# A change to a kernel

A Trainium2 kernel in raw Bass. Each change is traced through the code before it is run; then its result is given, and at the end why.

## The reference

~~~python
import numpy as np
import jax
import jax.numpy as jnp
def _softmax(x, axis=-1):
    return jax.nn.softmax(x, axis=axis)
def _gelu(x):
    return jax.nn.gelu(x, approximate=True)
def _silu(x):
    return jax.nn.silu(x)
def _sigmoid(x):
    return jax.nn.sigmoid(x)
def _layernorm(x, axis=-1, eps=1e-05):
    m = jnp.mean(x, axis=axis, keepdims=True)
    v = jnp.var(x, axis=axis, keepdims=True)
    return (x - m) / jnp.sqrt(v + eps)
def _scatter_add(tgt, idx, src, axis=0):
    return tgt.at[idx].add(src)
def _segment_sum(src, seg, n):
    return jax.ops.segment_sum(src, seg, n)
kernel_name = 'mk_adj_preln_d1_adj_r2_1dba7e'
def setup_inputs(seed: int=0):
    np.random.seed(seed)
    _w = jnp.asarray
    def _rec_inputs():
        import jax
        import jax.numpy as jnp
        _gk = jax.random.key(seed)
        x = -0.0002928 + 1 * jax.random.normal(jax.random.fold_in(_gk, 1), (4096, 256), jnp.float32)
        _a = jax.random.bernoulli(jax.random.fold_in(_gk, 2), 0.000488281, (4096, 4096))
        _a = jnp.logical_or(_a, jnp.swapaxes(_a, -1, -2))
        _a = jnp.logical_or(_a, jnp.eye(4096, dtype=bool))
        _af = _a.astype(jnp.float32)
        _af = _af * jax.random.uniform(jax.random.fold_in(_gk, 3), (4096, 4096), jnp.float32, 0.05, 1)
        adj = _af
        return (x, adj)
    x, adj = _rec_inputs()
    def _L0_gnn_setup():
        import jax, jax.numpy as jnp
        import numpy as np
        N = 4096
        DIN = 256
        DOUT = 256
        key = jax.random.key(seed)
        k1, k2, k3 = jax.random.split(key, 3)
        x = jax.random.normal(k1, (N, DIN), dtype=jnp.float32)
        adj = jax.random.uniform(k2, (N, N), dtype=jnp.float32)
        W = jax.random.normal(k3, (DIN, DOUT), dtype=jnp.float32) * (1.0 / np.sqrt(DIN))
        b = jnp.zeros((DOUT,), dtype=jnp.float32)
        return {'x': x, 'adj': adj, 'W': W, 'b': b}
    _L0_gnn_all = _L0_gnn_setup()
    _L0_gnn_in = {k: v for k, v in _L0_gnn_all.items() if k in ('W', 'b')}
    del _L0_gnn_all
    return {'x': x, 'adj': adj, 'L0_gnn_W': _L0_gnn_in['W'], 'L0_gnn_b': _L0_gnn_in['b']}
def reference(x, adj, L0_gnn_W, L0_gnn_b):
    import jax
    import jax.numpy as jnp
    def _L0_gnn_ref(x, adj, W, b):
        import jax, jax.numpy as jnp
        import numpy as np
        N = 4096
        DIN = 256
        DOUT = 256
        rowsum = adj.sum(axis=1)
        d_inv_sqrt = jnp.where(rowsum > 0, rowsum ** (-0.5), 0.0)
        normalized_adj = d_inv_sqrt[:, None] * adj * d_inv_sqrt[None, :]
        support = normalized_adj @ x
        out = support @ W + b
        return jax.nn.relu(out)
    h = jnp.maximum(_layernorm(x, axis=-1), 0.0)
    x = x + _L0_gnn_ref(h, adj, L0_gnn_W, L0_gnn_b)
    return x
_drawn_inputs = setup_inputs
def setup_inputs(seed=0):
    import zlib
    import numpy as np
    out = dict(_drawn_inputs(seed))
    spreads = {'L0_gnn_b': (0.0, 0.1)}
    factors = {}
    for name, (base, spread) in spreads.items():
        noise = np.random.default_rng([zlib.crc32(name.encode()), seed]).standard_normal(out[name].shape)
        drawn = base * np.exp(spread * noise) if base else spread * noise
        out[name] = jnp.asarray(drawn.astype(out[name].dtype))
    for name, factor in factors.items():
        out[name] = (out[name] * factor).astype(out[name].dtype)
    return out
~~~

## The kernel

This version passes the check below.

~~~python
from contextlib import ExitStack
import numpy as np
import concourse.bass as bass
from concourse import mybir
ALU = mybir.AluOpType
ACT = mybir.ActivationFunctionType
F32 = mybir.dt.float32
F32R = mybir.dt.float32r
P = 128
DMA = 16
EPS = 1e-5
TINY = float(np.finfo(np.float32).tiny)
PW = 512
BW = PW // P
SLOT = 4
WIDTHS = [2] * 14 + [4]
NP = 8
NB = 32
STEPS = len(WIDTHS)
LAST = STEPS - 1
FIRST = [sum(WIDTHS[:k]) for k in range(STEPS)]
NARROW = [w == 2 for w in WIDTHS]
RAW = 7
NC = NB // BW
EARLY = 6
HELD = 2
WARM = 20
def panel_order(k):
    return list(range(HELD, NP)) + list(range(HELD)) if k in (0, LAST) else list(range(NP))
def slot_table():
    table = []
    for k, width in enumerate(WIDTHS):
        n = SLOT // width
        order = panel_order(k)
        for q in range(NP // n):
            table.append((k, q, order[q * n:(q + 1) * n]))
    return table
SLOTS = slot_table()
BASE = [next(g for g, slot in enumerate(SLOTS) if slot[0] == k) for k in range(STEPS)]
def nat_table():
    table, m = [], EARLY
    for g in range(len(SLOTS)):
        end = min(EARLY + 2 + g + max(0, g - 20) // 8, 2 * NB)
        table.append(range(m, end))
        m = end
    return table
NATS = nat_table()
def summed_in(j):
    return next((g for g in range(len(SLOTS)) if 2 * j + 1 in NATS[g]), 0)
def scale_slots():
    table = {}
    for g, (k, q, _) in enumerate(SLOTS):
        for m in NATS[g]:
            if m % 2 and m // 2 >= RAW * BW:
                last = BASE[LAST] - 1
                table.setdefault(min(g + 2, last), []).append(m // 2)
    return table
MADE = scale_slots()
def slot_done(g):
    k, q, panels = SLOTS[g]
    return NP * k + (q + 1) * len(panels) if g >= 0 else 0
def pieces(g):
    return sum(2 if NARROW[k] else 1 for k, _, _ in SLOTS[:g + 1]) if g >= 0 else 0
def at_least(eng, sem, value):
    if value > 0:
        eng.wait_ge(sem, value)
def build(nc, x, x_t, adj, adj_t, w, b, d_dram, out):
    N, D = adj.shape[0], w.shape[0]
    FD = D // P
    HALF = N // 2
    LN = 5
    LA = 4
    RING = 3
    ROT = 2
    LX = 4
    adj_rows = adj.rearrange("(p j) (c k) -> j c p k", p=P, k=HALF)
    with ExitStack() as ctx:
        def sb(name, shape, dt=F32):
            return ctx.enter_context(nc.sbuf_tensor(name, shape, dt))
        def ps(name, shape):
            return ctx.enter_context(nc.psum_tensor(name, shape, F32))
        def sem(name):
            return ctx.enter_context(nc.semaphore(name))
        w_sb = sb("w_sb", [P, FD, D])
        b_sb = sb("b_sb", [P, FD])
        ident = sb("ident", [P, P])
        minus_half = sb("minus_half", [P, BW])
        stats = sb("stats", [P, NB, 6])
        mean2 = sb("mean2", [P, BW])
        mean_dif = sb("mean_dif", [P, BW])
        mean_dif2 = sb("mean_dif2", [P, BW])
        m2 = sb("m2", [P, BW])
        m2_eps = sb("m2_eps", [P, BW])
        var = sb("var", [P, BW])
        minus_mean = sb("minus_mean", [P, NB])
        rstd = sb("rstd", [P, NB])
        part = sb("part", [P, NB, 2])
        row_sum = sb("row_sum", [P, NB])
        row_safe = sb("row_safe", [P, NB])
        row_pos = sb("row_pos", [P, NB])
        row_pow = sb("row_pow", [P, NB])
        d = sb("d", [P, NB])
        s = sb("s", [P, NB])
        G = sb("G", [P, NB, 2, D], F32R)
        acc = sb("acc", [P, NP - HELD, FD, PW])
        nat = [sb(f"nat{e}", [P, HALF]) for e in range(LN)]
        at = [sb(f"at{e}", [P, SLOT, PW]) for e in range(LA)]
        hi = [sb(f"hi{e}", [P, SLOT, PW], F32R) for e in range(RING)]
        lo = [sb(f"lo{e}", [P, SLOT, PW], F32R) for e in range(RING)]
        turned = [sb(f"turned{e}", [P, BW * D]) for e in range(2)]
        def hT(c):
            return turned[c % 2][:, :].rearrange("p (f r) -> p f r", r=PW)
        def hW(c):
            return turned[c % 2][:, :].rearrange("p (t f) -> p t f", f=D)
        def h(c):
            if c < NP - HELD:
                flat = acc[:, c, :, :].rearrange("p f r -> p (f r)")
            else:
                e = c - (NP - HELD)
                flat = at[LA - 1][:, 2 * e:2 * e + 2, :].rearrange("p a k -> p (a k)")
            return flat.rearrange("p (t f) -> p t f", f=D)
        def d_row(i):
            n = HALF // PW
            return nat[i // n][:, i % n * PW:(i % n + 1) * PW]
        def x_out(pos):
            e = pos % LX
            flat = nat[2][:, e * BW * D:(e + 1) * BW * D] if e < 2 else turned[e - 2][:, :]
            return flat.rearrange("p (f r) -> p f r", r=PW)
        def total(pos):
            return acc[:, pos % (NP - HELD), :, :]
        held = [ps(f"held{e}", [P, FD, PW]) for e in range(HELD)]
        moved = [ps(f"moved{e}", [P, FD, PW]) for e in range(ROT)]
        x_landed = [sem(f"x_landed{e}") for e in range(NC)]
        w_landed = sem("w_landed")
        b_landed = sem("b_landed")
        nat_landed = [sem(f"nat_landed{e}") for e in range(LN)]
        at_landed = [sem(f"at_landed{e}") for e in range(LA)]
        d_saved = sem("d_saved")
        d_row_landed = [sem(f"d_row_landed{e}") for e in range(2)]
        x_out_landed = [sem(f"x_out_landed{e}") for e in range(LX)]
        consts_made = sem("consts_made")
        x_first = sem("x_first")
        mean_first = sem("mean_first")
        stats_made = sem("stats_made")
        mean_ready = sem("mean_ready")
        rstd_ready = sem("rstd_ready")
        h_ready = sem("h_ready")
        half_turned = sem("half_turned")
        half_hT_ready = sem("half_hT_ready")
        h_turned = sem("h_turned")
        hT_ready = sem("hT_ready")
        hW_done = sem("hW_done")
        hW_ready = sem("hW_ready")
        raw_hi_made = sem("raw_hi_made")
        raw_ready = sem("raw_ready")
        nat_summed = sem("nat_summed")
        s_ready = sem("s_ready")
        G_hi_made = sem("G_hi_made")
        G_ready = sem("G_ready")
        hi_ready = sem("hi_ready")
        lo_ready = sem("lo_ready")
        panel_done = sem("panel_done")
        half_done = sem("half_done")
        taken = sem("taken")
        scaled = sem("scaled")
        rectified = sem("rectified")
        out_ready = sem("out_ready")
        stored = [sem(f"stored{e}") for e in range(LX)]
        pool_step = sem("pool_step")
        uses = {}
        over = [None] * ROT
        def use(key, pair, signal, count):
            uses[key] = (pair, over[pair])
            over[pair] = (signal, count)
        for c in range(NC):
            use(("turn", c), c % ROT, hT_ready, c + 1)
        gathered = 0
        for k in range(STEPS):
            for pos, i in enumerate(panel_order(k)):
                if i >= HELD:
                    use(("panel", k, i), gathered % ROT, taken, gathered + 1)
                    gathered += 1
        def pair_of(key):
            return moved[uses[key][0]]
        def chunk_product(c):
            return held[c % HELD]
        def G_count(j):
            return j - RAW * BW + 1
        block = ctx.enter_context(nc.Block())
        @block.sync
        def _(sp):
            def load_x(c):
                sp.dma_start(h(c), x[c]).then_inc(x_landed[c], DMA)
            def save_d():
                sp.wait_ge(s_ready, NB)
                sp.dma_start(d_dram, d[:, :]).then_inc(d_saved, DMA)
            def spread_d():
                sp.wait_ge(d_saved, DMA)
                row = d_dram.rearrange("p j -> (p j)").rearrange("(o r) -> o r", o=1)
                for e in range(2):
                    half = row[:, e * HALF:(e + 1) * HALF]
                    sp.dma_start(nat[e][:, :], half.to_broadcast([P, HALF])).then_inc(d_row_landed[e], DMA)
            def load_nat(m):
                at_least(sp, nat_summed, m - LN + 1)
                sp.dma_start(nat[m % LN][:, :], adj_rows[m // 2, m % 2]).then_inc(nat_landed[m % LN], DMA)
            def load_slot(g):
                if g == LA - 1:
                    sp.wait_ge(h_turned, NC)
                at_least(sp, lo_ready, pieces(g - LA))
                sp.dma_start(at[g % LA][:, :, :], adj_t[g]).then_inc(at_landed[g % LA], DMA)
            half = BW // 2
            sp.dma_start(h(0)[:, 0:half, :], x[0][:, 0:half, :]).then_inc(x_first, DMA)
            sp.dma_start(w_sb[:, :, :], w.rearrange("(f p) n -> p f n", p=P)).then_inc(w_landed, DMA)
            sp.dma_start(h(0)[:, half:BW, :], x[0][:, half:BW, :]).then_inc(x_landed[0], DMA)
            load_x(1)
            for c in range(2, NC):
                load_x(c)
                if c < 7:
                    load_nat(c - 2)
            load_slot(0)
            load_nat(EARLY - 1)
            load_slot(1)
            sp.dma_start(b_sb[:, :], b).then_inc(b_landed, DMA)
            order = panel_order(LAST)
            for g, (k, q, _) in enumerate(SLOTS):
                if k == LAST and q == 1:
                    sp.wait_ge(nat_summed, 2 * NB)
                    sp.wait_ge(G_ready, G_count(NB - 1))
                    for pos in range(LX):
                        sp.dma_start(x_out(pos), x_t[order[pos]]).then_inc(x_out_landed[pos], DMA)
                if g == BASE[LAST]:
                    spread_d()
                for m in NATS[g]:
                    load_nat(m)
                if g == 0:
                    load_slot(2)
                if g + 3 < len(SLOTS):
                    load_slot(g + 3)
                if g == BASE[LAST] - 1:
                    save_d()
            for pos in range(NP - 1):
                sp.wait_ge(out_ready, pos + 1)
                sp.dma_start(out[order[pos]], x_out(pos)).then_inc(stored[pos % LX], DMA)
                if pos + LX < NP:
                    sp.wait_ge(stored[pos % LX], DMA * (pos // LX + 1))
                    sp.dma_start(x_out(pos), x_t[order[pos + LX]]).then_inc(x_out_landed[pos % LX], DMA)
            for f in range(FD):
                sp.wait_ge(out_ready, NP + f)
                sp.dma_start(out[order[NP - 1], :, f, :],
                             x_out(NP - 1)[:, f, :]).then_inc(stored[(NP - 1) % LX], DMA)
            for e in range(LX):
                pieces_stored = len(range(e, NP, LX)) + (FD - 1 if e == (NP - 1) % LX else 0)
                sp.wait_ge(stored[e], DMA * pieces_stored)
        @block.scalar
        def _(act):
            def sum_nat(m):
                act.wait_ge(nat_landed[m % LN], DMA * (m // LN + 1))
                nc.scalar.activation(nat[m % LN][:, :], nat[m % LN][:, :], ACT.Copy,
                                     accum_out=part[:, m // 2, m % 2:m % 2 + 1]).then_inc(nat_summed, 1)
            def round_slot(g):
                k = SLOTS[g][0]
                act.wait_ge(at_landed[g % LA], DMA * (g // LA + 1))
                at_least(act, panel_done, slot_done(g - RING))
                if not NARROW[k]:
                    nc.scalar.copy(hi[g % RING][:, :, :], at[g % LA][:, :, :]).then_inc(hi_ready, 1)
                    return
                for c in range(2):
                    j = FIRST[k] + c
                    act.wait_ge(s_ready, j + 1)
                    nc.scalar.activation(hi[g % RING][:, 2 * c:2 * c + 2, :], at[g % LA][:, 2 * c:2 * c + 2, :],
                                         ACT.Copy, scale=s[:, j:j + 1]).then_inc(hi_ready, 1)
            def take_turned(c):
                act.wait_ge(h_turned, c + 1)
                at_least(act, hW_done, c - 1)
                nc.scalar.copy(hT(c), pair_of(("turn", c))[:, :, :]).then_inc(hT_ready, 1)
            def take_first_half():
                act.wait_ge(half_turned, 1)
                columns = slice(0, PW // 2)
                nc.scalar.copy(hT(0)[:, :, columns],
                               pair_of(("turn", 0))[:, :, columns]).then_inc(half_hT_ready, 1)
            def take_second_half():
                act.wait_ge(h_turned, 1)
                columns = slice(PW // 2, PW)
                nc.scalar.copy(hT(0)[:, :, columns],
                               pair_of(("turn", 0))[:, :, columns]).then_inc(hT_ready, 1)
            def round_raw(c):
                act.wait_ge(hW_done, c + 1)
                nc.scalar.copy(G[:, BW * c:BW * (c + 1), 0, :],
                               chunk_product(c)[:, :, :].rearrange("p a (t f) -> p (a t) f", f=D)
                               ).then_inc(raw_hi_made, 1)
            def take_product(c):
                act.wait_ge(hW_done, c + 1)
                nc.scalar.copy(hW(c), chunk_product(c)[:, :, :].rearrange("p a (t f) -> p (a t) f", f=D)
                               ).then_inc(hW_ready, 1)
            def rectify(pos, f):
                act.wait_ge(scaled, FD * pos + f + 1)
                nc.scalar.activation(total(pos)[:, f, :], total(pos)[:, f, :], ACT.Relu,
                                     bias=b_sb[:, f:f + 1]).then_inc(rectified, 1)
            take_first_half()
            take_second_half()
            sum_nat(0)
            take_turned(1)
            for c in range(6):
                round_raw(c)
                take_turned(c + 2)
                if c < EARLY - 1:
                    sum_nat(c + 1)
            round_slot(0)
            round_raw(6)
            round_slot(1)
            take_product(7)
            for g, (k, q, _) in enumerate(SLOTS):
                if g + 2 < len(SLOTS):
                    round_slot(g + 2)
                for m in NATS[g]:
                    sum_nat(m)
                if k == LAST:
                    if q == 0:
                        act.wait_ge(b_landed, DMA)
                    else:
                        for f in range(FD):
                            rectify(q - 1, f)
            for f in range(FD):
                rectify(NP - 1, f)
        @block.gpsimd
        def _(pool):
            step = [0]
            def then(ins):
                step[0] += 1
                ins.then_inc(pool_step, 1)
                pool.wait_ge(pool_step, step[0])
            then(nc.gpsimd.memset(minus_half[:, :], -0.5))
            then(nc.gpsimd.memset(ident[:, :], 0.0))
            nc.gpsimd.affine_select(out=ident[:, :], in_=ident[:, :], compare_op=ALU.not_equal, fill=1.0,
                                    base=0, pattern=[[-1, P]], channel_multiplier=1).then_inc(consts_made, 1)
            def mean_of(c, first=0):
                tiles = slice(c * BW + first, (c + 1) * BW)
                pool.wait_ge(stats_made, BW * (c + 1))
                then(nc.gpsimd.tensor_tensor(out=mean2[:, first:BW], in0=stats[:, tiles, 1], in1=stats[:, tiles, 4],
                                             op=ALU.add))
                nc.gpsimd.tensor_scalar(minus_mean[:, tiles], mean2[:, first:BW], -0.5, None,
                                        ALU.mult).then_inc(mean_ready, 1)
                pool.wait_ge(mean_ready, c + 1)
            def mean_of_first():
                pool.wait_ge(stats_made, BW // 2)
                then(nc.gpsimd.tensor_tensor(out=mean2[:, 0:BW // 2], in0=stats[:, 0:BW // 2, 1],
                                             in1=stats[:, 0:BW // 2, 4], op=ALU.add))
                nc.gpsimd.tensor_scalar(minus_mean[:, 0:BW // 2], mean2[:, 0:BW // 2], -0.5, None,
                                        ALU.mult).then_inc(mean_first, 1)
            def rstd_of(c):
                tiles = slice(c * BW, (c + 1) * BW)
                then(nc.gpsimd.tensor_tensor(out=mean_dif[:, :], in0=stats[:, tiles, 1], in1=stats[:, tiles, 4],
                                             op=ALU.subtract))
                then(nc.gpsimd.tensor_tensor(out=m2[:, :], in0=stats[:, tiles, 2], in1=stats[:, tiles, 5],
                                             op=ALU.add))
                then(nc.gpsimd.tensor_tensor(out=mean_dif2[:, :], in0=mean_dif[:, :], in1=mean_dif[:, :],
                                             op=ALU.mult))
                then(nc.gpsimd.tensor_scalar(m2_eps[:, :], m2[:, :], 1.0 / D, EPS, ALU.mult, ALU.add))
                then(nc.gpsimd.tensor_scalar(mean_dif2[:, :], mean_dif2[:, :], 0.25, None, ALU.mult))
                then(nc.gpsimd.tensor_tensor(out=var[:, :], in0=mean_dif2[:, :], in1=m2_eps[:, :], op=ALU.add))
                nc.gpsimd.tensor_tensor(out=rstd[:, tiles], in0=var[:, :], in1=minus_half[:, :],
                                        op=ALU.pow).then_inc(rstd_ready, 1)
            def scale_of(j):
                one = slice(j, j + 1)
                pool.wait_ge(nat_summed, 2 * (j + 1))
                then(nc.gpsimd.tensor_tensor(out=row_sum[:, one], in0=part[:, j, 0:1], in1=part[:, j, 1:2],
                                             op=ALU.add))
                nc.gpsimd.tensor_scalar(row_pos[:, one], row_sum[:, one], 0.0, None, ALU.is_gt)
                then(nc.gpsimd.tensor_scalar(row_safe[:, one], row_sum[:, one], TINY, None, ALU.max))
                then(nc.gpsimd.tensor_tensor(out=row_pow[:, one], in0=row_safe[:, one], in1=minus_half[:, 0:1],
                                             op=ALU.pow))
                then(nc.gpsimd.tensor_tensor(out=d[:, one], in0=row_pow[:, one], in1=row_pos[:, one], op=ALU.mult))
                pool.wait_ge(rstd_ready, j // BW + 1)
                nc.gpsimd.tensor_tensor(out=s[:, one], in0=d[:, one], in1=rstd[:, one],
                                        op=ALU.mult).then_inc(s_ready, 1)
            mean_of_first()
            mean_of(0, BW // 2)
            mean_of(1)
            mean_of(2)
            mean_of(3)
            rstd_of(0)
            mean_of(4)
            scale_of(0)
            mean_of(5)
            rstd_of(1)
            mean_of(6)
            scale_of(1)
            mean_of(7)
            for j in range(2, NB):
                scale_of(j)
                if j < NC:
                    rstd_of(j)
        @block.vector
        def _(dve):
            def take_stats(c, tiles=range(BW)):
                for t in tiles:
                    if c == 0 and t == 0:
                        dve.wait_ge(x_first, DMA)
                    if t == (BW // 2 if c == 0 else 0):
                        dve.wait_ge(x_landed[c], DMA)
                    nc.vector.bn_stats(stats[:, c * BW + t, :], h(c)[:, t, :]).then_inc(stats_made, 1)
            def centre(c, tiles=range(BW)):
                for t in tiles:
                    j = BW * c + t
                    if c == 0 and t == 0:
                        dve.wait_ge(mean_first, 1)
                    if t == (BW // 2 if c == 0 else 0):
                        dve.wait_ge(mean_ready, c + 1)
                    nc.vector.tensor_scalar(h(c)[:, t, :], h(c)[:, t, :], minus_mean[:, j:j + 1], 0.0,
                                            ALU.add, ALU.max).then_inc(h_ready, 1)
            def rest_of_raw(c):
                dve.wait_ge(raw_hi_made, c + 1)
                tiles = slice(BW * c, BW * (c + 1))
                nc.vector.tensor_tensor(out=G[:, tiles, 1, :],
                                        in0=chunk_product(c)[:, :, :].rearrange("p a (t f) -> p (a t) f", f=D),
                                        in1=G[:, tiles, 0, :].bitcast(F32), op=ALU.subtract).then_inc(raw_ready, 1)
            def make_G(j):
                c = j // BW
                own = hW(c)[:, j % BW, :]
                dve.wait_ge(hW_ready, c - RAW + 1)
                dve.wait_ge(s_ready, j + 1)
                nc.vector.tensor_scalar(G[:, j, 0, :], own, s[:, j:j + 1], None, ALU.mult).then_inc(G_hi_made, 1)
                dve.wait_ge(G_hi_made, G_count(j))
                nc.vector.scalar_tensor_tensor(out=G[:, j, 1, :], in0=own, scalar=s[:, j:j + 1],
                                               in1=G[:, j, 0, :].bitcast(F32), op0=ALU.mult,
                                               op1=ALU.subtract).then_inc(G_ready, 1)
            def subtract(g, c=0):
                k = SLOTS[g][0]
                dve.wait_ge(hi_ready, pieces(g - 1) + c + 1)
                at_least(dve, panel_done, slot_done(g - RING))
                if NARROW[k]:
                    j = FIRST[k] + c
                    tiles = slice(2 * c, 2 * c + 2)
                    nc.vector.scalar_tensor_tensor(out=lo[g % RING][:, tiles, :], in0=at[g % LA][:, tiles, :],
                                                   scalar=s[:, j:j + 1], in1=hi[g % RING][:, tiles, :].bitcast(F32),
                                                   op0=ALU.mult, op1=ALU.subtract).then_inc(lo_ready, 1)
                else:
                    nc.vector.tensor_tensor(out=lo[g % RING][:, :, :], in0=at[g % LA][:, :, :],
                                            in1=hi[g % RING][:, :, :].bitcast(F32),
                                            op=ALU.subtract).then_inc(lo_ready, 1)
            def gather(k, pos):
                i = panel_order(k)[pos]
                if i < HELD:
                    return
                dve.wait_ge(panel_done, NP * k + pos + 1)
                own = acc[:, i - HELD, :, :]
                pair = pair_of(("panel", k, i))
                if k == 0:
                    nc.vector.tensor_copy(own, pair[:, :, :]).then_inc(taken, 1)
                else:
                    dve.wait_ge(taken, (NP - HELD) * (k - 1) + i - HELD + 1)
                    nc.vector.tensor_tensor(out=own, in0=pair[:, :, :], in1=own, op=ALU.add).then_inc(taken, 1)
            def scale_rows(pos):
                i = panel_order(LAST)[pos]
                dve.wait_ge(d_row_landed[i * PW // HALF], DMA)
                if i < HELD:
                    dve.wait_ge(out_ready, pos - (NP - HELD) + 1)
                    if pos < NP - 1:
                        dve.wait_ge(panel_done, NP * LAST + pos + 1)
                else:
                    dve.wait_ge(taken, (NP - HELD) * LAST + i - HELD + 1)
                for f in range(FD):
                    if pos == NP - 1:
                        dve.wait_ge(half_done, f + 1)
                    whole = held[i][:, f, :] if i < HELD else total(pos)[:, f, :]
                    nc.vector.tensor_tensor(out=total(pos)[:, f, :], in0=whole, in1=d_row(i),
                                            op=ALU.mult).then_inc(scaled, 1)
            def add_x(pos):
                dve.wait_ge(rectified, FD * (pos + 1))
                dve.wait_ge(x_out_landed[pos % LX], DMA * (pos // LX + 1))
                nc.vector.tensor_tensor(out=x_out(pos), in0=total(pos), in1=x_out(pos),
                                        op=ALU.add).then_inc(out_ready, 1)
            def add_last_x(f):
                pos = NP - 1
                dve.wait_ge(rectified, FD * pos + f + 1)
                dve.wait_ge(x_out_landed[pos % LX], DMA * (pos // LX + 1))
                nc.vector.tensor_tensor(out=x_out(pos)[:, f, :], in0=total(pos)[:, f, :], in1=x_out(pos)[:, f, :],
                                        op=ALU.add).then_inc(out_ready, 1)
            for half in (range(BW // 2), range(BW // 2, BW)):
                take_stats(0, half)
                centre(0, half)
            take_stats(1)
            centre(1)
            take_stats(2)
            centre(2)
            for c in range(3, NC):
                take_stats(c)
                rest_of_raw(c - 3)
                centre(c)
            rest_of_raw(5)
            for c in range(2):
                subtract(0, c)
            for c in range(2):
                subtract(1, c)
            for g, (k, q, panels) in enumerate(SLOTS):
                if NARROW[k] and NARROW[SLOTS[g + 2][0]]:
                    for p in range(2):
                        gather(k, 2 * q + p)
                        subtract(g + 2, p)
                elif NARROW[k]:
                    for p in range(2):
                        gather(k, 2 * q + p)
                    subtract(g + 2)
                elif g + 2 < len(SLOTS):
                    subtract(g + 2)
                if g == 0:
                    rest_of_raw(6)
                for j in MADE.get(g, ()):
                    make_G(j)
                if k == LAST:
                    if q >= 1:
                        add_x(q - 1)
                    gather(k, q)
                    scale_rows(q)
            for f in range(FD):
                add_last_x(f)
        @block.tensor
        def _(pe):
            def pair_free(key):
                if uses[key][1] is not None:
                    signal, count = uses[key][1]
                    pe.wait_ge(signal, count)
            def turn(c, tiles=range(BW)):
                key = ("turn", c)
                pair_free(key)
                for t in tiles:
                    pe.wait_ge(h_ready, BW * c + t + 1)
                    for f in range(FD):
                        mm = nc.tensor.transpose(pair_of(key)[:, f, t * P:(t + 1) * P],
                                                 h(c)[:, t, f * P:(f + 1) * P], ident[:, :])
                mm.then_inc(h_turned if tiles[-1] == BW - 1 else half_turned, 1)
            def project(c, halves=range(2)):
                half = BW // 2
                at_least(pe, raw_ready, c - 1)
                if halves[-1] == 1:
                    pe.wait_ge(hT_ready, c + 1)
                else:
                    pe.wait_ge(half_hT_ready, 1)
                for a in halves:
                    for t in range(half):
                        tile = half * a + t
                        for f in range(FD):
                            mm = nc.tensor.matmul(chunk_product(c)[:, a, t * D:(t + 1) * D],
                                                  hT(c)[:, f, tile * P:(tile + 1) * P], w_sb[:, f, :],
                                                  start=(f == 0), stop=(f == FD - 1))
                if halves[-1] == 1:
                    mm.then_inc(hW_done, 1)
            def multiply(k, pos, i, g, p):
                if i < HELD:
                    into = held[i]
                    if k == 0:
                        if i == 0:
                            pe.wait_ge(raw_ready, RAW)
                        else:
                            pe.wait_ge(hW_ready, 1)
                else:
                    into = pair_of(("panel", k, i))
                    pair_free(("panel", k, i))
                n = len(SLOTS[g][2])
                outer = [(c, f) for f in range(FD) for c in range(WIDTHS[k])] if (k, pos) == (LAST, NP - 1) else \
                    [(c, f) for c in range(WIDTHS[k]) for f in range(FD)]
                for c, f in outer:
                    j = FIRST[k] + c
                    t = c * n + p
                    if f == 0 and (c == 0 or NARROW[k]):
                        pe.wait_ge(hi_ready, pieces(g - 1) + c + 1)
                        pe.wait_ge(lo_ready, pieces(g - 1) + c + 1)
                    if f == 0 and pos == 0:
                        if j < RAW * BW:
                            pe.wait_ge(raw_ready, j // BW + 1)
                        else:
                            pe.wait_ge(G_ready, G_count(j))
                    begins = c == 0 and (i >= HELD or k == 0)
                    ends = c == WIDTHS[k] - 1 and (i >= HELD or k == LAST)
                    big, small = (G[:, j, a, f * P:(f + 1) * P] for a in range(2))
                    nc.tensor.matmul(into[:, f, :], big, hi[g % RING][:, t, :], start=begins, stop=False)
                    nc.tensor.matmul(into[:, f, :], big, lo[g % RING][:, t, :], start=False, stop=False)
                    mm = nc.tensor.matmul(into[:, f, :], small, hi[g % RING][:, t, :], start=False, stop=ends)
                    if (k, pos) == (LAST, NP - 1) and c == WIDTHS[k] - 1:
                        mm.then_inc(half_done, 1)
                if (k, pos) != (LAST, NP - 1):
                    mm.then_inc(panel_done, 1)
            pe.wait_ge(consts_made, 1)
            for _ in range(WARM):
                nc.tensor.transpose(moved[1][:, 0, 0:P], ident[:, :], ident[:, :])
            turn(0, range(BW // 2))
            pe.wait_ge(w_landed, DMA)
            project(0, range(1))
            turn(0, range(BW // 2, BW))
            project(0, range(1, 2))
            turn(1)
            for c in range(1, NC):
                if c + 1 < NC:
                    turn(c + 1)
                project(c)
            for g, (k, q, panels) in enumerate(SLOTS):
                for p, i in enumerate(panels):
                    pos = q * len(panels) + p
                    multiply(k, pos, i, g, p)
def kernel(**inputs):
    import concourse.bacc as bacc
    from concourse.bass_utils import run_bass_kernel_spmd
    x, adj, w, b = (np.asarray(inputs[name]) for name in ("x", "adj", "L0_gnn_W", "L0_gnn_b"))
    n, dim = x.shape
    blocks = adj.reshape(NP, PW, P, NB)
    slots = [blocks[panels, :, :, FIRST[k]:FIRST[k] + WIDTHS[k]].transpose(2, 3, 0, 1).reshape(P, SLOT, PW)
             for k, _, panels in SLOTS]
    arrays = {
        "in_x": np.ascontiguousarray(x.reshape(P, NP, BW, dim).transpose(1, 0, 2, 3)),
        "in_x_t": np.ascontiguousarray(x.reshape(NP, PW, dim // P, P).transpose(0, 3, 2, 1)),
        "in_adj": np.ascontiguousarray(adj),
        "in_adj_t": np.ascontiguousarray(np.stack(slots)),
        "in_w": np.ascontiguousarray(w),
        "in_b": np.ascontiguousarray(b.reshape(dim // P, P).T),
    }
    nc = bacc.Bacc("TRN2", target_bir_lowering=False, num_devices=1, dynamic_dma_scratch_size=1024)
    args = [nc.dram_tensor(name, a.shape, mybir.dt.from_np(a.dtype), kind="ExternalInput").ap()
            for name, a in arrays.items()]
    d_dram = nc.dram_tensor("d_dram", (P, NB), F32).ap()
    out = nc.dram_tensor("out", arrays["in_x_t"].shape, F32, kind="ExternalOutput").ap()
    build(nc, *args, d_dram, out)
    r = run_bass_kernel_spmd(nc, [arrays], core_ids=[0])
    return np.ascontiguousarray(np.asarray(r.results[0]["out"]).transpose(0, 3, 2, 1)).reshape(n, dim)
~~~

## The check

Each version is built for the chip and then run in the instruction-level simulator with its race detector on. The run must end, and the outputs must be finite and agree with the reference within bounds. A version can fail by a data race, a semaphore race, a deadlock, NaN or inf, wrong values, a read of memory that it has not written, or a refusal by the build. The simulator fills memory that was never written with NaN and refuses most reads of bytes that still belong to an earlier tile. The race detector takes semaphore waits and drains, with what follows from them, as order. Queue order serves between TensorE's matmuls and transposes, except in the row-tile case below; on another engine it does not order a compute instruction's write after an earlier compute instruction's read, whatever the distance. It also counts as data races, when nothing orders them, two engines on one PSUM bank and 32-partition quadrant, reads included; two matmuls from different row tiles of one tiling mode into one bank and quadrant; and two Pool instructions in which different Q7 cores both read or both write the same 16 partitions, the cores being counted from each operand's start partition. A wait on an engine's compute instruction covers its earlier compute instructions. Most reads of SBUF or PSUM bytes last written under another tensor's name are refused, padding included.

## Change 1, to the kernel above

~~~diff
--- before.py
+++ after.py
@@ -210,8 +210,8 @@
                 sp.dma_start(at[g % LA][:, :, :], adj_t[g]).then_inc(at_landed[g % LA], DMA)
             half = BW // 2
             sp.dma_start(h(0)[:, 0:half, :], x[0][:, 0:half, :]).then_inc(x_first, DMA)
+            sp.dma_start(h(0)[:, half:BW, :], x[0][:, half:BW, :]).then_inc(x_landed[0], DMA)
             sp.dma_start(w_sb[:, :, :], w.rearrange("(f p) n -> p f n", p=P)).then_inc(w_landed, DMA)
-            sp.dma_start(h(0)[:, half:BW, :], x[0][:, half:BW, :]).then_inc(x_landed[0], DMA)
             load_x(1)
             for c in range(2, NC):
                 load_x(c)
@@ -281,8 +281,7 @@
             def take_second_half():
                 act.wait_ge(h_turned, 1)
                 columns = slice(PW // 2, PW)
-                nc.scalar.copy(hT(0)[:, :, columns],
-                               pair_of(("turn", 0))[:, :, columns]).then_inc(hT_ready, 1)
+                nc.scalar.copy(hT(0)[:, :, columns], moved[1][:, :, columns]).then_inc(hT_ready, 1)
             def round_raw(c):
                 act.wait_ge(hW_done, c + 1)
                 nc.scalar.copy(G[:, BW * c:BW * (c + 1), 0, :],
@@ -298,14 +297,16 @@
                                      bias=b_sb[:, f:f + 1]).then_inc(rectified, 1)
             take_first_half()
             take_second_half()
-            sum_nat(0)
             take_turned(1)
             for c in range(6):
                 round_raw(c)
+                if c < 2:
+                    sum_nat(c)
                 take_turned(c + 2)
-                if c < EARLY - 1:
-                    sum_nat(c + 1)
+                if 2 <= c < EARLY - 1:
+                    sum_nat(c)
             round_slot(0)
+            sum_nat(EARLY - 1)
             round_raw(6)
             round_slot(1)
             take_product(7)
@@ -380,8 +381,8 @@
             mean_of(3)
             rstd_of(0)
             mean_of(4)
+            mean_of(5)
             scale_of(0)
-            mean_of(5)
             rstd_of(1)
             mean_of(6)
             scale_of(1)
@@ -523,27 +524,27 @@
             def turn(c, tiles=range(BW)):
                 key = ("turn", c)
                 pair_free(key)
+                into = moved[1] if (c, tiles[0]) == (0, BW // 2) else pair_of(key)
                 for t in tiles:
                     pe.wait_ge(h_ready, BW * c + t + 1)
                     for f in range(FD):
-                        mm = nc.tensor.transpose(pair_of(key)[:, f, t * P:(t + 1) * P],
+                        mm = nc.tensor.transpose(into[:, f, t * P:(t + 1) * P],
                                                  h(c)[:, t, f * P:(f + 1) * P], ident[:, :])
                 mm.then_inc(h_turned if tiles[-1] == BW - 1 else half_turned, 1)
-            def project(c, halves=range(2)):
+            def project(c, tiles=range(BW)):
                 half = BW // 2
-                at_least(pe, raw_ready, c - 1)
-                if halves[-1] == 1:
-                    pe.wait_ge(hT_ready, c + 1)
-                else:
-                    pe.wait_ge(half_hT_ready, 1)
-                for a in halves:
-                    for t in range(half):
-                        tile = half * a + t
-                        for f in range(FD):
-                            mm = nc.tensor.matmul(chunk_product(c)[:, a, t * D:(t + 1) * D],
-                                                  hT(c)[:, f, tile * P:(tile + 1) * P], w_sb[:, f, :],
-                                                  start=(f == 0), stop=(f == FD - 1))
-                if halves[-1] == 1:
+                if tiles[0] == 0:
+                    at_least(pe, raw_ready, c - 1)
+                for tile in tiles:
+                    if c == 0 and tile == 0:
+                        pe.wait_ge(half_hT_ready, 1)
+                    if tile == (half if c == 0 else 0):
+                        pe.wait_ge(hT_ready, c + 1)
+                    own = chunk_product(c)[:, tile // half, tile % half * D:(tile % half + 1) * D]
+                    for f in range(FD):
+                        mm = nc.tensor.matmul(own, hT(c)[:, f, tile * P:(tile + 1) * P], w_sb[:, f, :],
+                                              start=(f == 0), stop=(f == FD - 1))
+                if tiles[-1] == BW - 1:
                     mm.then_inc(hW_done, 1)
             def multiply(k, pos, i, g, p):
                 if i < HELD:
@@ -584,15 +585,14 @@
             for _ in range(WARM):
                 nc.tensor.transpose(moved[1][:, 0, 0:P], ident[:, :], ident[:, :])
             turn(0, range(BW // 2))
+            turn(0, range(BW // 2, BW))
             pe.wait_ge(w_landed, DMA)
-            project(0, range(1))
-            turn(0, range(BW // 2, BW))
-            project(0, range(1, 2))
-            turn(1)
-            for c in range(1, NC):
-                if c + 1 < NC:
-                    turn(c + 1)
-                project(c)
+            for c, n in enumerate((3, 2, 1, 0, 0, 0, 0)):
+                if n:
+                    project(c, range(n))
+                turn(c + 1)
+                project(c, range(n, BW))
+            project(NC - 1)
             for g, (k, q, panels) in enumerate(SLOTS):
                 for p, i in enumerate(panels):
                     pos = q * len(panels) + p
~~~

### Trace

1. The hunks in order.
- sync: the load of the second half of `h(0)` moves ahead of the `w_sb` load; semaphores `x_landed[0]`, `w_landed` unchanged.
- scalar `take_second_half`: reads `moved[1][:, :, 256:512]` instead of `pair_of(("turn", 0))`, which is `moved[0]`.
- scalar main: `sum_nat` calls shift later; touches `nat`, `part`, `nat_summed`.
- gpsimd: `mean_of(5)` moves before `scale_of(0)`.
- tensor `turn`: second half of chunk 0 writes `moved[1]`.
- tensor `project`: takes a tile range; waits move inside the loop.
- tensor main: both halves of turn 0 first, then projections of chunks 0, 1, 2 split 3/1, 2/2, 1/3 around the next turn.

2. Sync order. The three DMAs go to disjoint memory with their own semaphores: `x_first`, `x_landed[0]`, `w_landed`, each reaching 16 from one DMA. `x_landed[0]` is waited at 16. This closes.

3. PSUM geometry. `moved[e]` is [128, 2, 512] fp32, so f=0 and f=1 each occupy one 2 KiB bank; four pairs fill the 8 banks. In the first half, turn 0 writes columns 0..255 of `moved[0]`, both banks, then increments `half_turned`. ScalarE reads them in `take_first_half`. The second half now goes to `moved[1]`, so TensorE may write while ScalarE reads `moved[0]`: different banks, hence no collision. Both halves on `moved[0]` without a wait would have collided; the move to `moved[1]` is what permits the new order.

4. WARM transposes write `moved[1][:, 0, 0:128]`, on TensorE too, before the turn. Columns 0..127 against 256..511, same engine, full-width tiles; queue order serves. Nothing reads the warm columns.

5. Who next writes `moved[1]`? `turn(1)`, key ("turn",1), pair 1. `uses[("turn",1)]` is `(1, None)` since `over[1]` starts as None. So `pair_free` waits for nothing. `turn(1)` writes `moved[1]` columns 0..511, while ScalarE must finish reading columns 256..511 in `take_second_half`. Is there an order? PE before `turn(1)`: c=0, n=3, `project(0, range(3))`. Tile 0 waits `half_hT_ready` 1; tile 2 equals `half`=2 and c == 0, so it waits `hT_ready >= 1`, incremented by `take_second_half`. That copy is complete by then, and PE issues `turn(1)` afterwards in program order. The order exists through the third tile. This closes the suspicion precisely because n is 3, not 2.

6. `turn(2)`: pair 0, over = (hT_ready, 1+0): use ("turn",2) → `(0,(hT_ready,1))`. `moved[0]` was read by `take_first_half` (before `take_second_half` on ScalarE; a wait on a later ScalarE instruction covers earlier ones). `turn(3)`: waits hT_ready 2, given by `take_turned(1)`. Good.

7. hT values. `hT(0)` is `turned[0]`; columns 0..255 are written by the first copy, 256..511 by the second. Transposed tile t=2 lands at `into[:, f, 256:384]`, matching the columns copied. PE's tiles 0,1 read the first half after `half_hT_ready`; tiles 2,3 after `hT_ready` 1. Concurrent ScalarE writing of columns 256..511 and PE reading 0..255 in SBUF are disjoint bytes. `half_turned` is incremented by the first call (`tiles[-1]`=1) and `h_turned` by the second (3). Fine.

8. `project` later chunks. Loop: c=0: project(0,0..2), turn(1), project(0,3). c=1: project(1,0..1), turn(2), project(1,2..3). c=2: project(2,0), turn(3), project(2,1..3). c=3..6: turn(c+1), project(c, range(0,4)). Finally project(7). With n=0, `range(n,BW)` starts at 0, so raw_ready wait happens. For n>0 the first call has tiles[0]=0. For c≥1, tile 0 waits `hT_ready >= c+1`. For c=0, tile 3 has no wait, but program order after tile 2 covers it. hW_done increments once per chunk at tile 3. Counts agree.

9. Is the accumulation broken by interposed turns? Each tile's f=0/f=1 pair is contiguous; the bank flags clear per `start`, on `held` banks with one open group at a time. Turns write `moved` banks. Closed.

10. Deadlock. project(1, 0..1) precedes turn(2), needing hT_ready 2. ScalarE: first half, second half, take_turned(1) waits h_turned 2 (turn(1) done); `at_least(hW_done, 0)` none. Good. Then round_raw(0) waits hW_done 1: project(0,3) follows turn(1) with no extra wait. sum_nat(0), then take_turned(2): h_turned 3, hW_done≥1. turn(2) needs h_ready 12: DVE take_stats(2), centre(2), needs mean_ready 3. project(2, 0) needs raw_ready ≥ 1 and hT_ready 3. raw_ready 1: `rest_of_raw(0)` on DVE after take_stats(3), which needs x_landed[3]; raw_hi_made 1 from round_raw(0). Fine. turn(3) after project(2,0): h_ready 16 from centre(3), following rest_of_raw(0), and mean_ready 4. No cycle. take_turned(3): hW_done 2; project(1) already done. 

11. hT WAR: `turned[1]` by take_turned(3) waits hW_done≥2; take_turned(2) writes `turned[0]`, waits hW_done≥1. project(0)'s last tile now follows turn(1), still before hW_done 1. Closed. `held[0]` reuse by project(2): raw_ready≥1 covers rest_of_raw(0), and that instruction waited raw_hi_made.

12. sum_nat sequence: before loop none; c=0: 0, c=1: 1, c=2,3,4: 2,3,4; after round_slot(0): 5. Total 0..5, ascending; NATS[0] begins at m=6. EARLY=6, so 5 is summed once. But round_slot(0) waits `s_ready >= 1` and 2: scale_of(1) needs nat_summed 4, i.e. m 0..3, done by c=3. Does load 5 depend on anything? `load_nat(5)` waits nat_summed 1; load_slot(0) earlier has none. round_slot(1) has k=0, also j 0,1. Closed.

13. Gpsimd: scale_of(0) waits nat_summed 2: now m=1, summed at c=1 after round_raw(1). Pool order: rstd_of(0), mean_of(4), mean_of(5), scale_of(0). mean_of(5) needs stats_made 24, i.e. DVE take_stats(5), after centre(4), rest_of_raw(1), needing raw_hi_made 2 and mean_ready 5. round_raw(1) precedes sum_nat(1). centre(5) needs mean_ready 6, now not behind scale_of(0). mean_of(6) behind scale_of(0), rstd_of(1) (stats to 8): nat_summed 2 arises after round_raw(1). scale_of(1) before mean_of(7): nat_summed 4 at c=3, after round_raw(3), take_turned(4). take_turned(5) comes later at c=3. Sum_nat(3) needs c=2's take_turned(4): turn(4), h_ready 20, mean_of(4). round_raw(3): hW_done 4, project(3) after turn(4), raw_ready≥2 from rest_of_raw(1). No dependence on mean 7. `mean2` reuse between mean_of(4) and (5): mean_of ends with a wait on mean_ready. mean_of(5) then scale_of uses other buffers.

14. Weighing. The riskiest new access is `turn(1)` overwriting `moved[1]` without `pair_free`; it is closed by `pe.wait_ge(hT_ready, c + 1)` at tile 2 in `project(0, range(3))`. Also DVE's consumption of `moved[1]` lies far later. No fault was found; a pass is forecast.

Verdict before the run: it passes the check (chance of passing: 93 in 100).

### Result

The version passed the check. It also gave the right result on a Trainium2 chip.

## Why change 1 passed

A near version failed with a data race:

~~~text
PsumBankConflict: PSUM bank conflict (core 0): Activation READ(moved0) and the earlier PE WRITE(moved0) both use PSUM bank 4, partitions 0-31, and nothing orders them: the earlier instruction is PE instruction #25 and engine Activation is only synchronized with PE instructions through #24.
Prior Instruction I-2281 :  PE Matmult wait:S[h_ready]>=3 out=[dt.float32@moved0_set+256:[[1024, 128], [1, 128]]] in=[dt.float32@ident_set:[[128, 128], [1, 128]], dt.float32@acc_set+512:[[6144, 128], [1, 128]]] start_tensor_calc=True stop_tensor_calc=True is_transpose=True tile_size=(128, 128) tile_position=(0, 0) 
[cut]
~~~

From that version to this one:

~~~diff
--- before.py
+++ after.py
@@ -282,6 +282,5 @@
                 act.wait_ge(h_turned, 1)
                 columns = slice(PW // 2, PW)
-                nc.scalar.copy(hT(0)[:, :, columns],
-                               pair_of(("turn", 0))[:, :, columns]).then_inc(hT_ready, 1)
+                nc.scalar.copy(hT(0)[:, :, columns], moved[1][:, :, columns]).then_inc(hT_ready, 1)
             def round_raw(c):
                 act.wait_ge(hW_done, c + 1)
@@ -526,8 +525,9 @@
                 key = ("turn", c)
                 pair_free(key)
+                into = moved[1] if (c, tiles[0]) == (0, BW // 2) else pair_of(key)
                 for t in tiles:
                     pe.wait_ge(h_ready, BW * c + t + 1)
                     for f in range(FD):
-                        mm = nc.tensor.transpose(pair_of(key)[:, f, t * P:(t + 1) * P],
+                        mm = nc.tensor.transpose(into[:, f, t * P:(t + 1) * P],
                                                  h(c)[:, t, f * P:(f + 1) * P], ident[:, :])
                 mm.then_inc(h_turned if tiles[-1] == BW - 1 else half_turned, 1)
~~~

The change issues `turn(0, range(BW // 2, BW))` right after the first half. The first kernel put `project(0, range(1))` between them, and its `pe.wait_ge(half_hT_ready, 1)` ordered TensorE behind ScalarE's read. With that wait gone, `into = moved[1] if (c, tiles[0]) == (0, BW // 2)` separates the two by bank.

The near version kept both halves in `moved[0]`. Its message shows this: 20 warm-up transposes and 4 of the first half make 24, and PE instruction #25 is the first of the second half (`wait:S[h_ready]>=3`, offset +256). ScalarE's read of `moved0` was synchronized only through #24, on bank 4. The rule, in the check, the PSUM skill page and the message, goes by bank and quadrant, so disjoint columns do not help.

The new bank brings a second hazard: `pair_free(("turn", 1))` waits for nothing, yet `turn(1)` overwrites `moved[1]`. The call `project(0, range(3))` closes it, because tile 2 reaches `pe.wait_ge(hT_ready, c + 1)`, met when `take_second_half` has finished reading. A count of 2 there would leave it open (not run).

The trace in hindsight. The forecast was right. Steps 3 and 5 decided it: separate banks for the halves, then the `hT_ready` wait at tile 2 before `turn(1)`.

Step 13 is false at "take_turned(5) comes later at c=3"; its "Sum_nat(3) needs c=2's take_turned(4)" is true but stops one turn short. For c=3 the code runs `round_raw(3)`, `take_turned(5)`, then `sum_nat(3)`. So `sum_nat(3)` needs turn 5, `h_ready` 24 and `mean_ready` 6. `mean_of(5)` stands before `scale_of(1)` on Pool, so no cycle arises and the conclusion stands.

The run settles the deadlock doubts of steps 10, 12 and 13. The near run confirms step 3's remark about both halves on `moved[0]`.

To carry over. When TensorE work is moved ahead of the wait that ordered it behind a PSUM reader, check that the new write uses another bank. Then check which printed wait frees that new bank before its next writer, since the buffer's own bookkeeping may hold none.
